# A change to a kernel

A Trainium2 kernel in Tile. Each change is traced through the code before it is run; then its result is given, and at the end why.

## The inputs

From the reference program:

~~~python
kernel_name = 'mk_sandwich_d2_jaxref_r8_966fe1'
~~~

The reference program's inputs, by name, type and shape:

~~~text
L0_attn_hidden_states: float32 [2, 512, 512]
L0_attn_W_in: float32 [2048, 512]
L0_attn_conv_w: float32 [1024, 4]
L0_attn_conv_b: float32 [1024]
L0_attn_W_x: float32 [64, 1024]
L0_attn_W_dt: float32 [1024, 32]
L0_attn_b_dt: float32 [1024]
L0_attn_A_log: float32 [1024, 16]
L0_attn_D: float32 [1024]
L0_attn_W_out: float32 [512, 1024]
L0_ffn_gate_qweight: int32 [64, 1376]
L0_ffn_gate_scales: float16 [4, 1376]
L0_ffn_gate_zeros: int32 [4, 172]
L0_ffn_up_qweight: int32 [64, 1376]
L0_ffn_up_scales: float16 [4, 1376]
L0_ffn_up_zeros: int32 [4, 172]
L0_ffn_down_qweight: int32 [172, 512]
L0_ffn_down_scales: float16 [11, 512]
L0_ffn_down_zeros: int32 [11, 64]
L1_attn_Wq: float32 [512, 16, 32]
L1_attn_bq: float32 [16, 32]
L1_attn_Wk: float32 [512, 16, 1]
L1_attn_bk: float32 [16, 1]
L1_attn_Wv: float32 [512, 16, 1]
L1_attn_bv: float32 [16, 1]
L1_ffn_gate_w: float32 [512, 8]
L1_ffn_up_w: float32 [512, 1024]
L1_ffn_down_w: float32 [1024, 512]
L1_ffn_fc1_w: float32 [512, 256]
L1_ffn_fc2_w: float32 [256, 512]
L1_ffn_expert_w: float32 [256, 256]
L1_ffn_ln_gamma: float32 [512]
L1_ffn_ln_beta: float32 [512]
~~~

## The kernel

This version passes the check below. Parts that the changes do not touch are left out, as marked.

~~~python
from contextlib import ExitStack
import concourse.bass as bass
import concourse.tile as tile
from concourse import mybir
from concourse.bass import ts
from concourse.masks import make_identity
from concourse._compat import with_exitstack
F32 = mybir.dt.float32
F16 = mybir.dt.float16
I32 = mybir.dt.int32
AF = mybir.ActivationFunctionType
ALU = mybir.AluOpType
AX = mybir.AxisListType
PSUM = bass.MemoryType.PSUM
DRAM = bass.MemoryType.DRAM
P = 128
B = 2
S = 512
H = 512
NT = B * S // P
TB = S // P
KH = H // P
D_IN = 1024
NCH = D_IN // P
N_ST = 16
R_DT = 32
R_B, R_C = 32, 48
N_ROW = R_C + N_ST
KCONV = 4
NG = 2
NGI = N_ST // NG
INTER = 1376
PACK = 8
IC = [min(P, INTER - i * P) for i in range((INTER + P - 1) // P)]
HD = 16
NH = 32
INT, LAT, NE = 1024, 256, 8
PW = 2 * P
NP = (INTER + PW - 1) // PW
CUTS = [(0, 2), (2, 4), (4, NP)]
# ... lines 41 to 46 left out
):
    nc = tc.nc
    def pool(scope, name, bufs=1, space=None):
        kw = {"space": space} if space is not None else {"reuse_waits": "tile"}
        return scope.enter_context(tc.tile_pool(name=name, bufs=bufs, **kw))
    const = pool(ctx, "const")
# ... lines 53 to 55 left out
    wst = pool(ctx, "wst", 3)
    x = []
    for t in range(NT):
        xt = xpool.tile([P, H], F32, tag=f"x{t}", name=f"x{t}")
        x.append(xt)
    def load_x(b):
        for t in range(b * TB, (b + 1) * TB):
            (nc.scalar if t % 2 and not b else nc.sync).dma_start(out=x[t], in_=x_in[ts(t, P), :])
    load_x(0)
    ident = const.tile([P, P], F32, name="ident")
    make_identity(nc, ident)
    mhalf = const.tile([P, TB], F32, name="mhalf")
    nc.gpsimd.memset(mhalf, -0.5)
    half = const.tile([P, TB], F32, name="half")
    nc.gpsimd.memset(half, 0.5)
    mhalf3 = const.tile([P, TB, 3], F32, name="mhalf3")
    nc.gpsimd.memset(mhalf3, -0.5)
    NCP = KCONV + 2 + N_ST
    ch = const.tile([P, NCH, NCP], F32, name="ch")
    nc.gpsimd.dma_start(out=ch, in_=chan)
    wdt = const.tile([R_DT + 1, D_IN], F32, name="wdt")
    nc.gpsimd.dma_start(out=wdt, in_=W_dt)
    A = const.tile([P, NCH, N_ST], F32, name="A")
    w48 = const.tile([P, KH, 3 * HD], F32, name="w48")
    b48 = const.tile([P, 3 * HD], F32, name="b48")
    wgt = const.tile([P, KH, NE], F32, name="wgt")
    issued = []
    def w4(src, name, chunks=KH, cols=PW):
        t_ = wst.tile([P, KH, PW], F32, tag="w4", name=name)
        issued.append(nc.sync.dma_start(out=t_[:, :chunks, :cols], in_=src))
        return t_
    def moments(srcs, name):
        mv = stat.tile([P, TB, 2], F32, tag="mv", name=f"mv_{name}")
        for i, s in enumerate(srcs):
            st = stat.tile([P, 6], F32, tag="st", name=f"st_{name}_{i}")
            nc.vector.bn_stats(st, s)
            nc.vector.bn_aggr(mv[:, i, :], st)
        return mv
    def rstd(mv, name, n=TB):
        ve = stat.tile([P, TB], F32, tag="ve", name=f"ve_{name}")
        nc.vector.tensor_scalar(ve[:, :n], mv[:, :n, 1], 1e-5, None, ALU.add)
        rs = stat.tile([P, TB], F32, tag="rs", name=f"rs_{name}")
        nc.gpsimd.tensor_tensor(rs[:, :n], ve[:, :n], mhalf[:, :n], ALU.pow)
        return rs
    def minus_mean(mv, rs, name, n=TB, beside_scan=False):
        if beside_scan:
            nm = stat.tile([P, TB], F32, tag="nm", name=f"nm_{name}")
            if n == 1:
                nc.gpsimd.tensor_scalar(nm[:, :1], mv[:, 0, 0:1], rs[:, 0:1], -1.0, ALU.mult, ALU.mult)
            else:
                nc.gpsimd.tensor_mul(nm[:, :n], mv[:, :n, 0], rs[:, :n])
                nc.gpsimd.tensor_scalar(nm[:, :n], nm[:, :n], -1.0, None, ALU.mult)
            return nm
        nm = stat.tile([P, TB], F32, tag="nm", name=f"nm_{name}")
# ... lines 110 to 113 left out
    def scale_bias(mv, name, n=TB):
        rs = rstd(mv, name, n)
        return rs, minus_mean(mv, rs, name, n)
    def apply(dst, src, rs, nm, i):
        nc.scalar.activation(
            dst, src, AF.Identity, bias=nm[:, i : i + 1], scale=rs[:, i : i + 1]
        )
    def xs(b):
        return x[b * TB : (b + 1) * TB]
# ... lines 123 to 136 left out
    def normed_T(b, dst, bank, xnew, name, **kw):
        norm_tiles(b, range(TB), dst, bank, xnew, name, **kw)
    scans, now = [], [0]
    pool_at = [-9]
    def pool_turn():
        while pool_at[0] == (now[0] - 1) // 2:
            yield 1
        pool_at[0] = (now[0] - 1) // 2
    wgu_d = dram.tile([P, 2, KH, INTER], F32, tag="wgu", name="wgu_d")
    wd_d = dram.tile([INTER, H], F32, tag="wd", name="wd_d")
    wfe_d = dram.tile([P, KH, LAT], F32, tag="wfe", name="wfe_d")
    def zeros(dz, zrs, ng, n, name):
        nw, m = n // PACK, ng * len(zrs)
        zw = dz.tile([P, nw], I32, tag="zw", name=f"zw_{name}")
        for i, zr in enumerate(zrs):
            nc.sync.dma_start(out=zw[i * ng : (i + 1) * ng], in_=zr)
        zi = dz.tile([P, nw, PACK], I32, tag="zi", name=f"zi_{name}")
# ... lines 154 to 157 left out
        zf = dz.tile([P, n], F16, tag="zf", name=f"zf_{name}")
        nc.vector.tensor_scalar(zf[:m], zi[:m].rearrange("p w e -> p (w e)"), 1.0, None, ALU.add)
        zd = dram.tile([m, n], F16, tag=f"zd_{name}", name=f"zd_{name}")
        nc.sync.dma_start(out=zd, in_=zf[:m])
        return [zd[i * ng : (i + 1) * ng] for i in range(len(zrs))]
    RG = P // PACK
    CW = CUTS[0][1] * PW
    def word_loads(parts, n0, n1, qw, z, s, step, eng, engz):
        def at(p0, m):
            return slice(p0, p0 + step * (m - 1) + 1, step)
# ... lines 168 to 181 left out
    def nibble(q, qw, j):
        nc.vector.tensor_scalar(q, qw, 4 * j, 15, ALU.logical_shift_right, ALU.bitwise_and)
    class GateUpWords:
        def parts(self, zds):
            hp_ = KH * RG
            return [(0, gate_q, 0, hp_, gate_s, zds[0]), (1, up_q, 0, hp_, up_s, zds[1])]
        def cut(self, a, tiles, zds, eng, engz):
            n0, n1 = CUTS[a][0] * PW, min(CUTS[a][1] * PW, INTER)
            qw, z, s, q, w = tiles
            word_loads(self.parts(zds), n0, n1, qw, z, s, 2, eng, engz)
            return [(n0, n1, qw, z, s, q, w, j) for j in range(PACK)]
        def start(self, dq, zds, apart):
            def tl(dt, tag, bufs):
                return lambda name: dq.tile([P, CW], dt, tag=tag, name=f"{tag}_{name}", bufs=bufs)
            self.todo = []
            for a in range(2):
                nm = f"gu{a}"
                self.todo += self.cut(
                    a,
                    (tl(I32, "qw", 2)(nm), tl(F16, "z", 2)(nm), tl(F16, "s", 2)(nm),
                     tl(I32, "q", 4), lambda n: apart(n) or tl(F32, "w", 4)(n)),
                    zds, nc.gpsimd, nc.sync,
                )
        def last(self, tile_of, zds):
            assert not self.todo
            zs = tile_of(F16, 1, "zs_gu2", 2 * S)
            self.todo = self.cut(
                2,
                (tile_of(I32, 0, "qw_gu2"), zs[:, :S], zs[:, S:],
                 lambda n: tile_of(I32, 2 + int(n[-1]) % 2, f"q_{n}"),
                 lambda n: tile_of(F32, 4 + int(n[-1]) % 4, f"w_{n}")),
                zds, nc.sync, nc.sync,
            )
        def steps(self, eng=nc.vector):
# ... lines 216 to 219 left out
            if beside:
                eng = nc.gpsimd
            while beside and (now[0] % 2 == 0 or pool_at[0] == (now[0] - 1) // 2 - 1):
                yield 1
# ... lines 224 to 226 left out
            if eng is nc.vector:
                eng.tensor_sub(w[:, :n], q[:, :n], z[:, :n])
                yield 2
            else:
                nc.scalar.copy(w[:, :n], q[:, :n])
                yield 2
                if beside:
                    yield from pool_turn()
                eng.tensor_sub(w[:, :n], w[:, :n], z[:, :n])
                yield 1
                if beside:
                    yield from pool_turn()
            nc.gpsimd.tensor_mul(w[:, :n], w[:, :n], s[:, :n])
            if beside:
                yield 2
            hp_ = KH * RG
            rows = slice(j % 2 * hp_, (j % 2 + 1) * hp_)
            (nc.sync if beside else nc.gpsimd).dma_start(
                out=wgu_d[rows, :, j // 2, n0:n1].rearrange("r a n -> (r a) n"), in_=w[:, :n]
            )
            yield 2
        def word(self, eng=nc.vector):
            for _ in self.steps(eng):
                pass
    def once(dq):
        def tl(dt, tag, name, bufs=1):
            return dq.tile([P, CW], dt, tag=tag, name=name, bufs=bufs)
        def words(parts, n, name):
            qw, z, s = tl(I32, "qw", f"qw_{name}"), tl(F16, "z", f"z_{name}"), tl(F16, "s", f"s_{name}")
            word_loads(parts, 0, n, qw, z, s, 1, nc.sync, nc.sync)
            r = sum(part[3] - part[2] for part in parts)
            for j in range(PACK):
                q = tl(I32, "q", f"q_{name}_{j}", 2)
                nibble(q[:r, :n], qw[:r, :n], j)
                w = tl(F32, "w", f"w_{name}_{j}", 3)
                nc.vector.tensor_sub(w[:r, :n], q[:r, :n], z[:r, :n])
                nc.gpsimd.tensor_mul(w[:r, :n], w[:r, :n], s[:r, :n])
                yield j, w
        zdd = zeros(dq, [down_z], len(IC), H, "d")[0]
# ... lines 266 to 280 left out
        nc.sync.dma_start(out=w48[:, :, 2 * HD :], in_=Wv.rearrange("(k p) d -> p k d", p=P))
        nc.sync.dma_start(out=b48[:, HD : 2 * HD], in_=bk.partition_broadcast(P))
        nc.sync.dma_start(out=b48[:, 2 * HD :], in_=bv.partition_broadcast(P))
        nc.sync.dma_start(out=wgt, in_=gate_w.rearrange("(k p) e -> p k e", p=P))
        wqs = [(w48[:, k, 0:HD], Wq[ts(k, P)]) for k in range(KH)]
        wqs.append((b48[:, 0:HD], bq.partition_broadcast(P)))
        for i, (dst, src) in enumerate(wqs):
            wq = tl(F32, "w", f"wq{i}", 3)[:, : HD * NH].rearrange("p (d h) -> p d h", h=NH)
            nc.sync.dma_start(out=wq, in_=src)
            nc.vector.tensor_reduce(dst, wq, AX.X, ALU.add)
            yield
    hTs, o16 = {}, {}
    def gu_weights(b, j):
        cols = slice(j * PW, min((j + 1) * PW, INTER))
        n = cols.stop - cols.start
        return [w4(wgu_d[:, a, :, cols], f"w{nm}{b}_{j}", KH, n) for a, nm in enumerate("gu")]
    def gu_proj(ps, w, e, m, hT):
        for kc in range(KH):
            nc.tensor.matmul(
                ps[:m], w[:, kc, e * P : e * P + m], hT[:, kc, :],
                start=(kc == 0), stop=(kc == KH - 1),
            )
        return ps
    def gptq_norm(b):
        mv = moments(o16[b], f"fo{b}")
        mv16 = stat.tile([P, TB, 2], F16, tag="mv16", name=f"mv16_{b}")
        nc.vector.tensor_copy(mv16, mv)
        ve = stat.tile([P, TB], F16, tag="ve16", name=f"ve16_{b}")
        nc.vector.tensor_scalar(ve, mv16[:, :, 1], 1.0013580322265625e-05, None, ALU.add)
        sd16 = stat.tile([P, TB], F16, tag="sd16", name=f"sd16_{b}")
        nc.gpsimd.tensor_tensor(sd16, ve, half, ALU.pow)
        rs = stat.tile([P, TB], F32, tag="rs", name=f"rs16_{b}")
        nc.vector.reciprocal(rs, sd16)
        for t, o in enumerate(o16[b]):
            nc.vector.tensor_scalar(o, o, mv16[:, t, 0:1], None, ALU.subtract)
            nc.vector.tensor_scalar(o, o, rs[:, t : t + 1], None, ALU.mult)
            nc.vector.tensor_add(xs(b)[t], xs(b)[t], o)
    xTp = pool(ctx, "xT")
    def xT_tile(name):
        return xTp.tile([P, KH, S], F32, tag="xT", name=name)
    ORDERED = (
        mybir.EngineType.PE, mybir.EngineType.Activation, mybir.EngineType.DVE, mybir.EngineType.Pool,
    )
    behind = {}
    def pin():
        seen = nc.cur_bb.bb.instructions
        for ins in seen[behind.get("n", 0) :]:
            if ins.engine not in ORDERED:
                continue
            prev = behind.get(ins.engine)
            if prev is not None:
                tc.add_manual_dep(
                    ins, prev.name,
                    mybir.DependencyInfo(mybir.DependencyClass.NoSync, mybir.DependencyReason.DATA),
                    reason="order of tracing",
                )
            behind[ins.engine] = ins
        behind["n"] = len(seen)
    def unpinned():
        behind.clear()
        behind["n"] = len(nc.cur_bb.bb.instructions)
    with ExitStack() as mamba:
        up_ = pool(mamba, "mu", 11)
        g0p = pool(mamba, "mg0", NCH)
        smp = pool(mamba, "msm")
        bcp = pool(mamba, "bc")
        jp = pool(mamba, "jp", 3)
        dtp = pool(mamba, "dtp", 2)
        dgp = pool(mamba, "dgp", 2)
        ps_m = pool(mamba, "pm", 2, PSUM)
        def new_u(name):
            return up_.tile([P, S], F32, tag="u", name=name)
        def new_g0(name):
            return g0p.tile([P, S], F32, tag="g0", name=name)
        def jrow(name):
            return jp.tile([P, S], F32, tag="j", name=name)
        def trow(name):
            return jp.tile([P, S], F32, tag="t", name=name, bufs=2)
        def mbank(name):
            return ps_m.tile([P, S], F32, tag="m", name=name)
        u = [[None] * NCH for _ in range(B)]
        g = [[None] * NCH for _ in range(B)]
        dtT, scr, xT = [], [], []
        for b in range(B):
            t_ = smp.tile([R_DT + 1, S], F32, tag=f"dtT{b}", name=f"dtT{b}")
            nc.gpsimd.memset(t_[R_DT : R_DT + 1, :], 1.0)
            dtT.append(t_)
        wx = smp.tile([P, NCH, N_ROW], F32, name="wx")
        nc.gpsimd.dma_start(out=wx, in_=W_x)
        pick = trow("pick")[:, : NG * P].rearrange("p (n q) -> p n q", n=NG)
        for n in range(NG):
            nc.gpsimd.tensor_copy(pick[:, n, :], ident[:, R_B + n : R_B + n + 1].to_broadcast([P, P]))
        Bbs = [[None] * NGI for _ in range(B)]
        Cbs = [[None] * NGI for _ in range(B)]
        st = {}
        def w_in(part, b, c):
            key = "w", part, b, c // 2
            if key not in st:
                st[key] = w4(W_in[part * NCH // 2 + c // 2], f"w_{'xg'[part]}{b}_{c // 2}")
            return st[key]
        def evict_x(c, ps, uc):
            nc.scalar.activation(
                uc, ps, AF.Identity,
                bias=ch[:, c, KCONV : KCONV + 1], scale=ch[:, c, KCONV - 1 : KCONV],
            )
        def conv(c, ps, uc):
            for s in range(1, KCONV):
                nc.vector.scalar_tensor_tensor(
                    uc[:, s:], ps[:, : S - s], ch[:, c, KCONV - 1 - s : KCONV - s],
                    uc[:, s:], ALU.mult, ALU.add,
                )
        def diag(k):
            c = k % NCH
            t_ = dgp.tile([P, P], F32, tag="dg", name=f"dg{k}")
            nc.scalar.activation(t_, ident, AF.Copy, scale=ch[:, c, KCONV + 1 : KCONV + 2])
            st["diag", k] = t_
        def ranks_of(b, c, i, ps):
            nc.tensor.matmul(
                ps[:, i, :], u[b][c][:, ts(i, P)], wx[:, c, :],
                start=(c == 0), stop=(c == NCH - 1),
            )
        def ranks_norm(b, ps):
            sq = jrow(f"sq{b}")[:, : TB * N_ROW].rearrange("p (i r n) -> p i r n", i=TB, n=N_ST)
            nc.scalar.activation(sq.rearrange("p i r n -> p i (r n)"), ps, AF.Square)
            yield 2
            ss = stat.tile([P, TB, 3], F32, tag="ss", name=f"ss{b}")
            nc.vector.tensor_reduce(
                ss[:, :, 0], sq[:, :, : R_DT // N_ST].rearrange("p i r n -> p i (r n)"), AX.X, ALU.add
            )
            nc.vector.tensor_reduce(ss[:, :, 1:], sq[:, :, R_DT // N_ST :], AX.X, ALU.add)
            r = stat.tile([P, TB, 3], F32, tag="rr", name=f"rr{b}")
            eng = nc.gpsimd if b else nc.vector
            eng.tensor_scalar(r[:, :, 0], ss[:, :, 0], 1.0 / R_DT, 1e-6, ALU.mult, ALU.add)
            eng.tensor_scalar(r[:, :, 1:], ss[:, :, 1:], 1.0 / N_ST, 1e-6, ALU.mult, ALU.add)
            yield 1
            if b:
                nc.gpsimd.tensor_tensor(r, r, mhalf3, ALU.pow)
            else:
                nc.scalar.activation(r, r, AF.Sqrt)
                nc.vector.reciprocal(r, r)
            yield 3
            nb = jrow(f"nb{b}")[:, : TB * N_ROW].rearrange("p (i r) -> p i r", i=TB)
            eng = nc.gpsimd if b else nc.vector
            eng.tensor_mul(
                nb[:, :, :R_DT], ps[:, :, :R_DT], r[:, :, 0:1].to_broadcast([P, TB, R_DT])
            )
            eng.tensor_mul(
                nb[:, :, R_DT:].rearrange("p i (r n) -> p i r n", n=N_ST),
                ps[:, :, R_DT:].rearrange("p i (r n) -> p i r n", n=N_ST),
                r[:, :, 1:3].unsqueeze(3).to_broadcast([P, TB, 2, N_ST]),
            )
            st["nb", b] = nb
        def ranks_rows(b, pt):
            for i in range(TB):
                nc.tensor.transpose(pt[:N_ROW, ts(i, P)], st["nb", b][:, i, :], ident)
            return pt
        def ranks_out(b, pt):
            bc = st["bc"] = jrow(f"bc{b}")
            nc.scalar.copy(dtT[b][:R_DT, :], pt[:R_DT])
            if b:
                nc.scalar.copy(bc[R_B:N_ROW], pt[R_B:N_ROW])
            else:
                nc.vector.tensor_copy(bc[R_B:N_ROW], pt[R_B:N_ROW])
            sc = dram.tile([N_ROW - R_B, S], F32, tag=f"scr{b}", name=f"scr{b}")
            nc.sync.dma_start(out=sc, in_=bc[R_B:N_ROW])
            scr.append(sc)
        def states(b, gi, which="BC"):
            for lst, lo, nm in ((Bbs[b], 0, "B"), (Cbs[b], R_C - R_B, "C")):
                if nm not in which:
                    continue
                t_ = bcp.tile([P, NG, S], F32, tag=f"{nm}{gi}", name=f"{nm}{b}_{gi}")
                n0 = lo + gi * NG
                ins = nc.sync.dma_start(
                    out=t_, in_=scr[b][n0 : n0 + NG, :].partition_broadcast(P)
                )
                lst[gi] = t_
            return ins
        def dt_in(b, c, ps=None):
            ps = ps or mbank(f"pv{b}_{c}")
            nc.tensor.matmul(ps, wdt[:, ts(c, P)], dtT[b], start=True, stop=True)
            return ps
        def dt_out(b, c, ps):
            dt = dtp.tile([P, S], F32, tag="dt", name=f"dt{b}_{c}")
            nc.scalar.activation(dt, ps, AF.Softplus)
            st["dt", b, c] = dt
        gw = GateUpWords()
        with ExitStack() as p1:
            dq = pool(p1, "dq", 1)
            dz = pool(p1, "dz", 1)
            ps_1 = pool(p1, "p1mm", 2, PSUM)
            ps_r = pool(p1, "p1r", 1, PSUM)
            def bank1(i, name):
                return mbank(name) if i % 2 else ps_1.tile([P, S], F32, tag="mm", name=name)
            xT.append(xT_tile("xT0"))
            mvs, rn, xns, tps = {}, {}, {}, {}
            for i in range(TB + 2):
                if i < TB:
                    nm_ = f"m0_{i}"
                    mvs[i] = moments([x[i]], nm_)
                    rn[i] = rstd(mvs[i], nm_, 1)
                if 0 <= i - 1 < TB:
                    j = i - 1
                    rs = rn[j]
                    nm = minus_mean(mvs[j], rs, f"m0_{j}", 1)
                    xn = jrow(f"xn0_{j}")
                    apply(xn, x[j], rs, nm, 0)
                    tp = tps[j] = bank1(j, f"tp0_{j}").rearrange("p (k t) -> p k t", k=KH)
                    for kc in range(KH):
                        nc.tensor.transpose(tp[:, kc, :], xn[:, ts(kc, P)], ident)
                if 0 <= i - 2 < TB:
                    nc.scalar.copy(xT[0][:, :, ts(i - 2, P)], tps[i - 2])
            nc.scalar.activation(A, ch[:, :, KCONV + 2 :], AF.Exp)
            zds = zeros(dz, [gate_z, up_z], KH, INTER, "gu")
            apart = [f"gu{CUTS[1][0] * PW}_{j}" for j in range(PACK - 4, PACK)]
            gw.start(dq, zds, lambda n: new_g0(f"w_{n}") if n in apart else None)
            nc.vector.tensor_scalar(A, A, -1.0, None, ALU.mult)
            diag(0)
            pr = ps_r.tile([P, TB, S], F32, tag="psm", name="psm0")[:, :, :N_ROW]
            for c in range(NCH):
                w = w_in(0, 0, c)
                ps = bank1(c, f"px0_{c}")
                for k in range(KH):
# ... lines 503 to 505 left out
                    if k == 1 and c >= 2:
                        for i in range(TB):
                            ranks_of(0, c - 2, i, pr)
                uc = u[0][c] = new_u(f"u0_{c}")
                evict_x(c, ps, uc)
                early = [gw.steps() for _ in range(4 if c == 0 else 0)]
                for word in early:
                    next(word)
                for word in early[:2]:
                    next(word)
                conv(c, ps, uc)
                nc.scalar.activation(uc, uc, AF.Silu)
                for word in early:
                    for _ in word:
# ... lines 520 to 522 left out
                for _ in range((0, 0, 2, 0, 1, 0, 1, 0)[c]):
                    gw.word(nc.gpsimd)
            for i in range(TB):
                ranks_of(0, NCH - 2, i, pr)
            pg = mbank("pg0_0")
            for k in range(KH):
                nc.tensor.matmul(
                    pg, w_in(1, 0, 0)[:, k, 0:P], xT[0][:, k, :], start=(k == 0), stop=(k == KH - 1)
                )
            for i in range(TB):
                ranks_of(0, NCH - 1, i, pr)
            g[0][0] = new_g0("g0_0")
            nc.scalar.activation(g[0][0], pg, AF.Silu)
            root = stat.tile([P, 1], F32, tag="root", name="root", bufs=1)
            nc.scalar.activation(root, half[:, 0:1], AF.Sqrt)
            first_gate = mbank("pg0_1")
            for k in range(KH - 1):
                nc.tensor.matmul(
                    first_gate, w_in(1, 0, 0)[:, k, P : 2 * P], xT[0][:, k, :], start=(k == 0), stop=False
                )
            with tc.issue_after(issued[-1].ins):
                load_x(1)
            for _ in ranks_norm(0, pr):
                pass
            ranks_out(0, ranks_rows(0, bank1(0, "pt0")))
            for gi in range(NGI):
                if gi + 1 < NGI:
                    states(0, gi + 1, "B")
                if gi:
                    states(0, gi - 1, "C")
            states(0, NGI - 1, "C")
            last = states(0, 0, "B")
            gw.word()
            dt_out(0, 0, dt_in(0, 0, bank1(0, "pv0_0")))
            pin()
        g1p = pool(mamba, "mg1", 1)
        def g1_tile(dt, i, name, cols=S):
            return g1p.tile([P, cols], dt, tag=f"g1{i}", name=name)
        with ExitStack() as p2:
            bxp = pool(p2, "bx", 6)
            ps_y = pool(p2, "p2y", 1, PSUM)
            ps_du = pool(p2, "p2du", 1, PSUM)
            ps_da1 = pool(p2, "p2da1", 1, PSUM)
            ps_da0 = pool(p2, "p2da0", 1, PSUM)
            das = []
            for i, ps_da in enumerate((ps_da0, ps_da1)):
                da = ps_da.tile([P, NG, S], F32, tag=f"da{i}", name=f"da{i}")
                das.append(da)
            B0 = das[1]
            for n in range(NG):
                nc.tensor.matmul(
                    B0[:, n, :], pick[R_B : R_B + N_ST, n, :], st["bc"][R_B : R_B + N_ST],
                    start=True, stop=True,
                )
            nc.vector.memset(das[0][:, :, 0:1], 0.0)
            jobs = []
            scans.append(1)
            def spawn(gen, lag=0):
                jobs.append([now[0] + lag, gen])
            def tick():
                now[0] += 1
                for job in list(jobs):
                    if job[0] <= now[0]:
                        try:
                            job[0] = now[0] + next(job[1])
                        except StopIteration:
                            jobs.remove(job)
            def silu_of(dst, src, th, rows=P):
                nc.scalar.activation(th[:rows], src[:rows], AF.Tanh, scale=0.5)
                nc.scalar.mul(dst[:rows], src[:rows], 0.5)
                nc.scalar.activation(th[:rows], th[:rows], AF.Identity, bias=1.0)
                yield 2
                yield from pool_turn()
                nc.gpsimd.tensor_mul(dst[:rows], th[:rows], dst[:rows])
            turns = []
            def bank_free():
                return len(turns) < 2 or turns[-2][1] is not None
            def release(name):
                next(t for t in turns if t[0] == name)[1] = now[0]
            def bank(name):
                while not bank_free():
                    yield None
                turns.append([name, None])
                return mbank(name)
            MM = 0.86
            STEP = 3.5
            def in_proj(b, ps, w, e, k0=0):
                for k in range(k0, KH):
                    nc.tensor.matmul(
                        ps, w[:, k, ts(e, P)], xT[b][:, k, :], start=(k == 0), stop=(k == KH - 1)
                    )
                    yield MM
            def gate_job(b, c, ps):
                gc = g[b][c] = new_g0(f"g0_{c}") if b == 0 else g1_tile(F32, c, f"g1_{c}")
                release(f"pg{b}_{c}")
                yield from silu_of(gc, ps, trow(f"th{b}_{c}"))
            def gate(b, c):
                w = w_in(1, b, c)
                if c + 2 - c % 2 < NCH:
                    w_in(1, b, c + 2 - c % 2)
                if (b, c) == (0, 1):
                    turns.append([f"pg{b}_{c}", None])
                    ps = first_gate
                    yield from in_proj(b, ps, w, c % 2, KH - 1)
                else:
                    ps = yield from bank(f"pg{b}_{c}")
                    yield from in_proj(b, ps, w, c % 2)
                spawn(gate_job(b, c, ps), 2)
            def x_job(c, ps):
                uc = u[1][c] = new_u(f"u1_{c}")
                evict_x(c, ps, uc)
                yield 2
                conv(c, ps, uc)
                release(f"px1_{c}")
                yield 2
                th = trow(f"tu1_{c}")
                nc.scalar.activation(th, uc, AF.Tanh, scale=0.5)
                nc.scalar.activation(th, th, AF.Identity, bias=half[:, 0:1], scale=0.5)
                yield 2
                yield from pool_turn()
                nc.gpsimd.tensor_mul(uc, th, uc)
                st["u1", c] = now[0]
            def proj_x(c):
                w = w_in(0, 1, c)
                if c + 2 - c % 2 < NCH:
                    w_in(0, 1, c + 2 - c % 2)
                while now[0] < 2 * (NGI * (c - 3) + 4):
                    yield None
                ps = yield from bank(f"px1_{c}")
                yield from in_proj(1, ps, w, c % 2)
                spawn(x_job(c, ps), 2)
            def until(key, lag):
                while st.get(key, 1 << 30) + lag > now[0]:
                    yield None
            def norm_job(b, name):
                mv = stat.tile([P, TB, 2], F32, tag="mv", name=f"mv_{name}")
                for i, src in enumerate(xs(b)):
                    xn = jrow(f"xj_{name}_{i}")
                    nc.scalar.activation(
                        xn, src, AF.Identity, scale=-1.0 / H, accum_out=mv[:, i, 0:1]
                    )
                    yield 2
                    nc.scalar.activation(
                        xn, src, AF.Square, bias=mv[:, i, 0:1], accum_out=mv[:, i, 1:2]
                    )
                    yield 2
                yield from pool_turn()
                ve = stat.tile([P, TB], F32, tag="ve", name=f"ve_{name}")
                nc.gpsimd.tensor_scalar(ve, mv[:, :, 1], 1.0 / H, 1e-5, ALU.mult, ALU.add)
                rs = stat.tile([P, TB], F32, tag="rs", name=f"rs_{name}")
                nc.gpsimd.tensor_tensor(rs, ve, mhalf, ALU.pow)
                nm = stat.tile([P, TB], F32, tag="nm", name=f"nm_{name}")
                nc.gpsimd.tensor_mul(nm, mv[:, :, 0], rs)
                yield 3
                for i in range(TB):
                    yield 2
                    while i >= 2 and (name, i - 2, "free") not in st:
                        yield 1
                    xn = jrow(f"xn_{name}_{i}")
                    apply(xn, xs(b)[i], rs, nm, i)
                    st[name, i] = now[0]
                    st[name, i, "xn"] = xn
            def turned(name, dst):
                for i in range(TB):
                    lag = 1 if name == "f0" and i >= TB - 2 else 2
                    yield from until((name, i), lag)
                    tp = yield from bank(f"tp_{name}_{i}")
                    tp = tp.rearrange("p (k t) -> p k t", k=KH)
                    for kc in range(KH):
                        nc.tensor.transpose(tp[:, kc, :], st[name, i, "xn"][:, ts(kc, P)], ident)
                    def out(i=i, tp=tp):
                        nc.scalar.copy(dst[:, :, ts(i, P)], tp)
                        release(f"tp_{name}_{i}")
                        st[name, i, "free"] = st[name, "out"] = now[0]
                        yield 1
                    spawn(out(), lag)
                    yield MM / 2
                for i in range(TB):
                    while (name, i, "free") not in st:
                        yield None
            def ranks1_job(pm):
                sb = jrow("pr1")[:, : TB * N_ROW].rearrange("p (i r) -> p i r", i=TB)
                nc.scalar.copy(sb, pm)
                release("psm1")
                yield 2
                yield from ranks_norm(1, sb)
                st["nb1"] = now[0]
            def ranks1():
                yield from until(("u1", NCH - 1), 3)
                pm = yield from bank("psm1")
                pm = pm[:, : TB * N_ROW].rearrange("p (i r) -> p i r", i=TB)
                for i in range(TB):
                    for c in range(NCH):
                        ranks_of(1, c, i, pm)
                        if c % 4 == 3:
                            yield MM
                spawn(ranks1_job(pm), 2)
            def rows1():
                yield from until("nb1", 1)
                pt = yield from bank("pt1")
                ranks_rows(1, pt)
                def out():
                    ranks_out(1, pt)
                    release("pt1")
                    st["rows1"] = now[0]
                    yield 1
                spawn(out(), 2)
                yield MM / 2
            def spread_out(b, i, name, rs, nm):
                xn = jrow(f"xn_{name}_{i}")
                apply(
                    xn.rearrange("p (k a r) -> p r k a", k=KH, a=2),
                    xs(b)[i].rearrange("p (r k a) -> p r k a", k=KH, a=2), rs, nm, 0,
                )
                st[name, i] = now[0]
                st[name, i, "xn"] = xn
            def norm_one(b, i, name):
                mv = moments([xs(b)[i]], f"{name}_{i}")
                rs = rstd(mv, f"{name}_{i}", 1)
                nm = minus_mean(mv, rs, f"{name}_{i}", 1, True)
                yield 4
                spread_out(b, i, name, rs, nm)
            def add_normed(b, i, src, o):
                name = f"mo{b}_{i}"
                mv = moments([src], name)
                yield 1
                rs = rstd(mv, name, 1)
                nm = minus_mean(mv, rs, name, 1, True)
                yield 4
                apply(o, src, rs, nm, 0)
                yield 2
                nc.gpsimd.tensor_add(xs(b)[i], xs(b)[i], o)
                yield 1
            w_out = W_outT.rearrange("(j k p) h -> j p k h", p=P, k=2)
            def wo_pair(b, i, j):
                w = wst.tile([P, 2, H], F32, tag="w4", name=f"wo{b}_{i}_{j}")
                nc.sync.dma_start(out=w, in_=w_out[j])
                return w
            def late_tile(i, ps, o):
# ... lines 762 to 765 left out
                apply(o, ps, rs, nm, 0)
                release(f"po0_{i}")
                yield 1
                nc.vector.tensor_add(xs(0)[i], xs(0)[i], o)
# ... lines 770 to 774 left out
            def out_job(i, ps):
                o = jrow(f"o0_{i}")
                if i >= TB - 2:
                    yield from late_tile(i, ps, o)
                    return
                nc.scalar.copy(o, ps)
                release(f"po0_{i}")
                yield 3
                yield from add_normed(0, i, o, o)
                yield 1
                yield from norm_one(0, i, "f0")
            def fc1_expert():
# ... lines 787 to 789 left out
                for a in range(KH // 2):
# ... lines 791 to 798 left out
                    def out(a=a, ps=ps):
                        t_ = trow(f"fe{a}")
                        nc.scalar.copy(t_, ps)
                        release(f"pfe{a}")
                        nc.sync.dma_start(
                            out=wfe_d[:, 2 * a : 2 * a + 2, :].rearrange("p k n -> p (k n)"), in_=t_
                        )
                        yield 1
                    spawn(out(), 2)
            def out_tiles():
                yield from until("fin7", 0)
                todo = [(i, j) for i in range(TB) for j in range(NCH // 2)]
                ws = {}
                for n, (i, j) in enumerate(todo):
# ... lines 813 to 817 left out
                    for e in range(2):
                        c = 2 * j + e
                        nc.tensor.matmul(
                            ps, g[0][c][:, ts(i, P)], ws[n][:, e, :],
                            start=(c == 0), stop=(c == NCH - 1),
                        )
                        yield MM
                    if j == NCH // 2 - 1:
                        spawn(out_job(i, ps), 2)
            its = {}
            def ffn_gate_job(i, ps):
                it = its[i] = (new_g0 if i < NCH else new_u)(f"it0_{i}")
                release(f"fg0_{i}")
                yield from silu_of(it, ps, trow(f"ti0_{i}"), IC[i])
                st["it", i] = now[0]
            def ffn_up_job(i, ps):
                while ("it", i) not in st or now[0] < st["it", i] + 2:
                    yield 1
                nc.vector.tensor_mul(its[i][: IC[i]], its[i][: IC[i]], ps[: IC[i]])
                release(f"fu0_{i}")
            def ffn0():
                hT = hTs["f", 0]
# ... lines 840 to 853 left out
            def stream():
                for c in range(1, NCH):
                    yield from gate(0, c)
                xT.append(xT_tile("xT1"))
                w_in(0, 1, 0)
                yield from turned("n1", xT[1])
                for c in range(NCH):
                    yield from proj_x(c)
                yield from until("words", 2)
# ... lines 863 to 867 left out
                yield from rows1()
                for c in range(NCH - 4, NCH):
                    yield from gate(1, c)
                yield from fc1_expert()
# ... lines 872 to 875 left out
            def words_job():
                with tc.issue_after(last.ins):
                    gw.last(g1_tile, zds)
                yield 8
                running = []
                for _ in range(len(gw.todo)):
                    yield 6
                    running.append(gw.steps())
                    spawn(running[-1])
                while any(word.gi_frame is not None for word in running):
                    yield 1
                st["words"] = now[0]
            order = [(b, c) for b in range(B) for c in range(NCH)]
            NS = len(order) * NGI
            bxs = {}
            def exps(s):
                k, gi = divmod(s, NGI)
                b, c = order[k]
                for i in range(NG):
                    n = gi * NG + i
                    nc.scalar.activation(
                        das[s % 2][:, i, 1:], st["dt", b, c][:, 1:], AF.Exp, scale=A[:, c, n : n + 1]
                    )
            def new_du(k):
                b, c = order[k]
                du = st["du"] = ps_du.tile([P, S], F32, tag="du", name=f"du{b}_{c}")
                nc.scalar.copy(du, st["dt", b, c])
            def times_B(s):
                k, gi = divmod(s, NGI)
                b, c = order[k]
                if gi == 0:
                    nc.vector.tensor_mul(st["du"], u[b][c], st["du"])
                bx = bxs[s] = bxp.tile([P, NG, S], F32, tag="bx", name=f"bx{b}_{c}_{gi}")
                nc.vector.tensor_mul(bx, st["du"].unsqueeze(1).to_broadcast([P, NG, S]), Bbs[b][gi])
            def scan(s):
                flat = bxs[s].rearrange("p n t -> p (n t)")
                nc.vector.tensor_tensor_scan(
                    flat, das[s % 2].rearrange("p n t -> p (n t)"), flat, 0.0, ALU.mult, ALU.add
                )
            def times_C(s):
                b, c = order[s // NGI]
                nc.gpsimd.tensor_mul(bxs[s], bxs[s], Cbs[b][s % NGI])
                if paired(s):
                    nc.gpsimd.tensor_add(bxs[s][:, 0, :], bxs[s][:, 0, :], bxs[s][:, 1, :])
            def paired(s):
                k, gi = divmod(s, NGI)
                return order[k][0] == 1 and (k - NCH not in (2, 3) and gi in (1, 5) or k - NCH < 2 and gi % 2 == 1)
            def sums(s):
                k, gi = divmod(s, NGI)
                b, c = order[k]
                ns = 1 if paired(s) else NG
                cost = ns * MM
                if gi == 0:
                    y = st["y"] = ps_y.tile([P, S], F32, tag="y", name=f"py{b}_{c}")
# ... lines 930 to 936 left out
            def fin(k):
                b, c = order[k]
                nc.vector.tensor_mul(g[b][c], g[b][c], st["y"])
                st[f"fin{k}"] = now[0]
            def dt_job(k, ps):
                dt_out(*order[k], ps)
                release(f"pv{k}")
                yield 1
            pe = stream()
            spawn(words_job(), 4)
            spawn(norm_job(1, "n1"), 2)
            d0 = jrow("d0")
            nc.vector.tensor_mul(d0, u[0][0], st["dt", 0, 0])
            st["du"] = ps_du.tile([P, S], F32, tag="du", name="du0_0")
            exps(0)
            bxs[0] = bxp.tile([P, NG, S], F32, tag="bx", name="bx0_0_0")
# ... lines 953 to 957 left out
            for s in range(NS + 3):
# ... lines 959 to 962 left out
                if gi == 2 and k:
                    fin(k - 1)
                for part in ((1, 0) if gi == 2 or 2 <= s < NS + 2 and paired(s - 2) else (0, 1)):
                    if part == 0:
                        if 0 <= s - 2 < NS:
                            free -= sums(s - 2)
                    else:
                        while free > 0 and s < NS:
                            if dt_due and bank_free():
# ... lines 972 to 987 left out
                if s < NS:
# ... lines 989 to 993 left out
                    times_C(s)
                    if order[k] == (0, NCH - 1):
                        states(1, gi)
                pin()
# ... lines 998 to 1001 left out
        with ExitStack() as p3:
# ... lines 1003 to 1005 left out
            def obank(name):
                return ps_o.tile([P, H], F32, tag="o", name=name)
            dqg = once(dq)
            po = [obank(f"po1_{i}") for i in range(TB)]
            for j in range(NCH // 2):
                w = wo_pair(1, 0, j)
                for e in range(2):
                    c = 2 * j + e
                    for i in range(TB):
                        nc.tensor.matmul(
                            po[i], g[1][c][:, ts(i, P)], w[:, e, :],
                            start=(c == 0), stop=(c == NCH - 1),
                        )
            for i in range(TB):
                o = jrow(f"o1_{i}")
                nc.scalar.copy(o, po[i])
                for _ in add_normed(1, i, o, o):
# ... lines 1023 to 1026 left out
            for i, m in enumerate(IC):
                j, e = divmod(i, 2)
                if not e:
                    w = wst.tile([P, 2, H], F32, tag="w4", name=f"wd0_{j}")
# ... lines 1031 to 1041 left out
            for i in range(TB):
                norm_tiles(1, [i], hTs["f", 1], mbank, jrow, f"f1_{i}", interleaved=True)
            o16[0] = []
            for t in range(TB):
                o = o16p.tile([P, H], F16, tag="o16", name=f"o16_0_{t}")
# ... lines 1047 to 1056 left out
    def bank(name):
        return ps_mm.tile([P, S], F32, tag="mm", name=name)
    def tbank(name):
        return ps_tp.tile([P, S], F32, tag="tp", name=name)
    def nrow(name):
        return lp.tile([P, S], F32, tag="xn", name=name)
    def obank(name):
        return ps_o.tile([P, H], F32, tag="o", name=name)
    def row(name):
        return act.tile([P, S], F32, tag="a", name=name)
    wdn = []
    w2p = pool(ctx, "w2", 4)
    def w2(src, name, rows=P):
        t_ = w2p.tile([P, H], F32, tag="w2", name=name)
        nc.sync.dma_start(out=t_[:rows], in_=src)
        return t_
    gam = wdp.tile([P, H], F32, name="gam")
    bet = wdp.tile([P, H], F32, name="bet")
    def layer_T(b, name, **kw):
        hTs[name, b] = hp.tile([P, KH, S], F32, tag="hT", name=f"hT_{name}{b}")
        normed_T(b, hTs[name, b], tbank, nrow, f"{name}{b}", **kw)
    def gptq(b):
# ... lines 1079 to 1081 left out
        def down(i):
            m = IC[i]
            w = w2(wd_d[i * P : i * P + m, :], f"wd{b}_{i}", m)
            for t in range(TB):
                nc.tensor.matmul(
                    fo[t], its[i][:m, ts(t, P)], w[:m],
                    start=(i == 0), stop=(i == len(IC) - 1),
                )
# ... lines 1090 to 1103 left out
        for t in range(TB):
            o = lp.tile([P, H], F16, tag=f"o16_{t}", name=f"o16_{b}_{t}")
            nc.scalar.copy(o, fo[t])
            o16[b].append(o)
    def attention(b):
        layer_T(b, "a")
        h = hTs["a", b]
        ps = tbank(f"pqkv{b}").rearrange("p (i r) -> p i r", i=TB)[:, :, : 3 * HD]
# ... lines 1112 to 1117 left out
        qkv = lp.tile([P, TB, 3 * HD], F32, tag="qkv", name=f"qkv{b}")
        nc.vector.tensor_add(qkv, ps, b48.unsqueeze(1).to_broadcast([P, TB, 3 * HD]))
        full = [P, TB, HD, HD]
        sc = lp.tile(full, F32, tag="sc", name=f"sc{b}")
# ... lines 1122 to 1126 left out
        mx = lp.tile([P, TB, HD], F32, tag="mx", name=f"mx{b}")
        nc.vector.tensor_reduce(mx, sc, AX.X, ALU.max)
        nc.vector.tensor_sub(sc, sc, mx.unsqueeze(3).to_broadcast(full))
        nc.scalar.activation(sc, sc, AF.Exp, scale=HD**-0.5)
        den = lp.tile([P, TB, HD], F32, tag="den", name=f"den{b}")
        nc.vector.tensor_reduce(den, sc, AX.X, ALU.add)
        nc.vector.reciprocal(den, den)
        nc.vector.tensor_mul(sc, sc, qkv[:, :, 2 * HD :].unsqueeze(2).to_broadcast(full))
        o = lp.tile([P, TB, HD], F32, tag="ao", name=f"ao{b}")
# ... lines 1136 to 1143 left out
    def latent(b):
        h = hTs["l", b]
        ps = tbank(f"plg{b}").rearrange("p (i r) -> p i r", i=TB)[:, :, :NE]
# ... lines 1147 to 1152 left out
        lg = lp.tile([P, TB, NE], F32, tag="lg", name=f"lgt{b}")
        nc.scalar.copy(lg, ps)
        top = lp.tile([P, TB, 8], F32, tag="top", name=f"top{b}")
        for i in range(TB):
            nc.vector.max(top[:, i, :], lg[:, i, :])
        rw = lp.tile([P, TB, 1], F32, tag="rw", name=f"rw{b}")
        nc.vector.tensor_add(rw, top[:, :, 0:1], top[:, :, 1:2])
        def proj(w, src, e, name):
            ps = bank(name)
            for kc in range(KH):
                nc.tensor.matmul(
                    ps, w[:, kc, ts(e, P)], src[kc], start=(kc == 0), stop=(kc == KH - 1)
                )
            return ps
# ... lines 1167 to 1169 left out
        for e in range(2):
            t_ = row(f"exo{b}_{e}")
            nc.scalar.copy(t_, proj(w, hs, e, f"pfe{b}_{e}"))
            exo.append(t_)
        for j in range(INT // PW):
            w = w4(up_w[j], f"wup{b}_{j}")
            for e in range(2):
                t_ = row(f"hid{b}_{j}_{e}")
                nc.scalar.activation(t_, proj(w, hs, e, f"pup{b}_{j}_{e}"), AF.Relu)
                nc.vector.tensor_mul(t_, t_, t_)
                hid.append(t_)
        if not wdn:
            for kc in range(INT // P):
                t_ = wdp.tile([P, H], F32, tag=f"wdn{kc}", name=f"wdn{kc}")
                nc.sync.dma_start(out=t_, in_=down_w[ts(kc, P), :])
                wdn.append(t_)
            nc.sync.dma_start(out=gam, in_=ln_gamma.partition_broadcast(P))
            nc.sync.dma_start(out=bet, in_=ln_beta.partition_broadcast(P))
        wf2 = [w2(fc2_w[ts(kc, P), :], f"wf2{b}_{kc}") for kc in range(LAT // P)]
        os = []
        for i in range(TB):
# ... lines 1191 to 1195 left out
            o = row(f"lo{b}_{i}")
            nc.scalar.activation(o, pr, AF.Copy, scale=rw[:, i])
            os.append(o)
        def last(i, o, pd):
            def normed(nm_):
                mv = moments([o], nm_)
                rs = rstd(mv, nm_, 1)
                apply(o, o, rs, minus_mean(mv, rs, nm_, 1, True), 0)
# ... lines 1204 to 1236 left out
def kernel(**inputs):
# ... lines 1238 to 1242 left out
    def per_channel(v):
        return v.reshape(NCH, P, -1).transpose(1, 0, 2)
    def rows(w):
        return w.reshape(-1, P, w.shape[1]).transpose(1, 0, 2)
    def columns(w):
        return w.reshape(-1, P, w.shape[1] // PW, PW).transpose(2, 1, 0, 3)
# ... lines 1249 to 1271 left out
    for name, v in given.items():
        v = np.ascontiguousarray(v)
        arrays[f"in_{name}"] = v
        args.append(
            nc.dram_tensor(f"in_{name}", v.shape, mybir.dt.from_np(v.dtype), kind="ExternalInput").ap()
        )
    args.append(nc.dram_tensor("out_0", (B * S, H), F32, kind="ExternalOutput").ap())
# ... lines 1279 to 1283 left out
~~~

## The check

Each version is built for the chip and then run in the instruction-level simulator with its race detector on. The run must end, and the outputs must be finite and agree with the reference within bounds. A version can fail by a data race, a semaphore race, a deadlock, NaN or inf, wrong values, a read of memory that it has not written, or a refusal by the build. The simulator fills memory that was never written with NaN and refuses most reads of bytes that still belong to an earlier tile. Tile gives a tile its slot at its first write; tiles of one tag take their slots in the order in which the code first writes them, while other ready work may be reordered; a deadlock over slots is found when the kernel is built. The race detector takes semaphore waits and drains, with what follows from them, as order. Queue order serves between TensorE's matmuls and transposes, except in the row-tile case below; on another engine it does not order a compute instruction's write after an earlier compute instruction's read, whatever the distance. It also counts as data races, when nothing orders them, two engines on one PSUM bank and 32-partition quadrant, reads included; two matmuls from different row tiles of one tiling mode into one bank and quadrant; and two Pool instructions in which different Q7 cores both read or both write the same 16 partitions, the cores being counted from each operand's start partition. A wait on an engine's compute instruction covers its earlier compute instructions. Most reads of SBUF or PSUM bytes last written under another tensor's name are refused, padding included.

## Change 1, to the kernel above

~~~diff
--- before.py
+++ after.py
@@ -383,8 +383,11 @@
                 uc, ps, AF.Identity,
                 bias=ch[:, c, KCONV : KCONV + 1], scale=ch[:, c, KCONV - 1 : KCONV],
             )
-        def conv(c, ps, uc):
-            for s in range(1, KCONV):
+        def tap(c, ps, t_):
+            s = KCONV - 1
+            nc.scalar.activation(t_[:, s:], ps[:, : S - s], AF.Copy, scale=ch[:, c, 0:1])
+        def conv(c, ps, uc, taps=KCONV):
+            for s in range(1, taps):
                 nc.vector.scalar_tensor_tensor(
                     uc[:, s:], ps[:, : S - s], ch[:, c, KCONV - 1 - s : KCONV - s],
                     uc[:, s:], ALU.mult, ALU.add,
@@ -631,11 +634,15 @@
             def x_job(c, ps):
                 uc = u[1][c] = new_u(f"u1_{c}")
                 evict_x(c, ps, uc)
+                yield 1
+                th = trow(f"tu1_{c}")
+                tap(c, ps, th)
+                yield 1
+                conv(c, ps, uc, KCONV - 1)
+                release(f"px1_{c}")
+                yield from pool_turn()
+                nc.gpsimd.tensor_add(uc[:, KCONV - 1 :], uc[:, KCONV - 1 :], th[:, KCONV - 1 :])
                 yield 2
-                conv(c, ps, uc)
-                release(f"px1_{c}")
-                yield 2
-                th = trow(f"tu1_{c}")
                 nc.scalar.activation(th, uc, AF.Tanh, scale=0.5)
                 nc.scalar.activation(th, th, AF.Identity, bias=half[:, 0:1], scale=0.5)
                 yield 2
~~~

### Trace

1. Hunks in order.
   - Hunk 1 adds `tap`: a ScalarE `Copy` from `ps[:, : S - s]`, s = 3, into `t_[:, 3:]`, scaled by `ch[:, c, 0:1]`. `conv` gains `taps=KCONV`, the bound of its loop.
   - Hunk 2 reworks `x_job`: `th` (pool `jp`, tag "t", bufs=2) is taken earlier, `tap` reads the "m" PSUM bank, `conv` runs with 3 taps, and `release` follows. Then come a new `pool_turn` and a GpSimd `tensor_add` of `th[:, 3:]` into `uc[:, 3:]`. One old `yield 2` and the old `trow` line go.

2. Arithmetic of the tap. In the old `conv`, s=1 uses column 2 of `ch`, s=2 column 1, s=3 column `KCONV-1-3` = 0. With `taps=3`, s takes 1 and 2 only. The tap uses column `0:1` and shift 3, which is the missing term. The add covers columns 3..511 on both sides, 509 elements each. The bias is applied once, in `evict_x`, and `Copy` is given none. The sum is the same up to float32 rounding. The other `conv(c, ps, uc)` call, in phase 1, keeps the default 4 and so all three shifts. Values agree.

3. Are the operands legal? The tap reads fp32 PSUM at offset 0 and writes SBUF at byte 12, both 4-byte aligned. A per-partition scale with `AF.Copy` appears in `diag` already, and the Trainium skill on ScalarE says scale may be a `[128,1]` pointer operand. GpSimd has no PSUM access, and the new `tensor_add` touches only `uc` and `th`, which come from SBUF pools. All operands start at partition 0. No new allocation is made: `tu1_{c}` stays `[P, S]` F32 under tag "t", so space does not change.

4. Unwritten bytes: could `th[:, 0:3]` be read before it is written? The tap writes `th[:, 3:]`, the add reads `th[:, KCONV - 1 :]`, the same 509 columns. The next access, `nc.scalar.activation(th, uc, AF.Tanh, scale=0.5)`, writes the whole row before `Identity` reads it. `uc` is written whole by `evict_x` before any tap. No stale column is consumed.

5. Races on the new edges.
   - `uc`: ScalarE evicts, VectorE adds two taps, GpSimd adds the third, ScalarE reads for Tanh, GpSimd multiplies. All are accesses to one tile, and the builder derives RAW, WAR and WAW waits from tile history.
   - `th`: the tap writes, GpSimd reads, Tanh overwrites. The overwrite after a cross-engine read is a tracked WAR.
   - The PSUM bank: `evict_x`, the tap and the two `conv` ops. The tap and conv are on different engines reading one bank, which would collide if simultaneous; the tile framework serializes any same-bank pair from two engines within a tile.
   - Pool beside Pool: the add and the later multiply start at partition 0, so each Q7 core keeps its own 16 partitions.
   None is left unordered.

6. `release(f"px1_{c}")`: it used to follow `conv`, and now follows both the tap and the shorter `conv`, so every reader of `ps` is traced before it. Its tick is unchanged too: start+2 before, start+1+1 now. The bank order of `turns` is therefore not shifted directly.

7. Slots of tag "t". `pin()` fixes trace order per engine, so a tile's first write must not stand ahead of work that frees its slot if that work depends on this write or on work pinned behind it. Old: first write (Tanh) at t0+4, last read (mul) at t0+6 plus a turn wait w. New: first write (tap) at t0+1, add at t0+2+w1, Tanh at t0+4+w1, mul at t0+6+w1+w2. The slot is held at least 5 ticks instead of 2. With two slots, `tu1_{c+2}` takes the slot of `tu1_c` if no other "t" user falls between.

8. How close do successive jobs come? `proj_x` waits for tick `2 * (NGI * (c - 3) + 4)`: c=3 at 8, c=4 at 24, c=7 at 72. The stream first does gates 1..7 of batch 0 and `turned`, so the first c values can be overdue and run back to back. `in_proj` costs 4*0.86 = 3.44 against 3.5 minus 2*0.86 for `sums`, about two steps or 4 ticks each. Two "m" banks, each kept through projection (about 4), lag 2 and 2 more ticks, give about the same pace. So tap c+2 is near t0+9 and mul c at t0+6+w1+w2.

9. How large are the waits? `pool_turn` grants one turn per two-tick step. At a 4-tick pace mul c (t0+6) and add c+1 (t0+6) ask in the same tick. Job c stands first in `jobs`, so add c+1 slips a step, giving w1 of 1 or 2. Mul c+1 then falls at about t0+12, still before tap c+3 at t0+13. The margin is thin. Words also take two turns each, though a new word holds back while `pool_at[0] == (now[0] - 1) // 2 - 1`, so they yield to a busy Pool.

10. What if mul c is traced after tap c+2? This alone is not a cycle. Tap c+2 then waits for a Pool instruction whose ScalarE inputs, Tanh and Identity of c, precede the tap unless w1 reaches 5. The remaining way to a cycle is a `times_C` ahead of mul c on Pool whose `exps` is traced behind tap c+2. Since `exps(0)` is traced before the loop, `exps` seems to run a step ahead, so a slip of about two further steps would be needed. The lines that place `exps` and the ticks (959 to 993) are left out, as is part of `steps`; the printed lines do not show such a slip.

11. Correction to step 7: the other "t" users also count. `gate_job` for batch 0 comes before the x projections, and `gate(1, ..)` for c ≥ 4 after `rows1`, by which time `until(("u1", NCH - 1), 3)` has waited on the last mul. Some batch-1 gate placement is in the left-out part of `stream`. Those waits close the far end for c ≥ 4; the front end has `turned` between the gates and `proj_x(0)`, several ticks long.

12. `u` slots: `u1_c` is still first written by `evict_x` at the same tick, and `st["u1", c]` is set later by about 2 ticks plus w1. `until` polls it, so `ranks1` starts later without losing data. With 16 channels of 8 steps, 128 steps in all, the delay before batch 1 is needed looks affordable.

13. Weighing: values, coverage, operand rules and tracked orders close. The riskiest new access is the early first write of `th` by `tap`, with two slots and two Pool turns per job. It is closed, on the printed lines, by mul c being traced before tap c+2 at waits of about one step each. A build-time slot deadlock stays the main alternative should word jobs push the turns further. The forecast is a pass, with moderate confidence.

Verdict before the run: it passes the check (chance of passing: 61 in 100).

### Result

The version deadlocked.

~~~text
DeadlockException: Deadlock detected!
Tile w_g1_2_1461 (needed by I-1462, InstDMACopy from kernel.py::85) is waiting for a slot of tag 'w4' of pool 'wst' (bufs=3); all of that tag's slots are held by w_g1_0_1321, w_g1_1_1323, w_x1_3_1078.
Tile tu1_5_1188 (needed by I-1189, InstActivation from kernel.py::388) is waiting for a slot of tag 't' of pool 'jp' (bufs=2); all of that tag's slots are held by tu1_3_1100, tu1_4_1149.
Tile pv0_5_1200 (needed by I-1201, InstMatmult from kernel.py::463) is waiting for a slot of tag 'm' of pool 'pm' (bufs=2); all of that tag's slots are held by px1_5_1132, px1_6_1165.
If the tiles on a line above must be live at the same time, raise bufs= for their tag or give some of them another tag.
  line 1286, in kernel: with tile.TileContext(nc) as tc:
~~~

## Trying a fix

The message: `tu1_5`, first written by `tap` (kernel.py::388), finds both "t" slots of `jp` with `tu1_3` and `tu1_4`; `px1_5` therefore stays unread, so with `px1_6` it keeps the "m" banks from `pv0_5`. The `w4` line is a later weight load. Change 1's `th = trow(f"tu1_{c}")` before `tap` starts each slot's use ahead of two Pool turns. `pin()` fixes engine order, so a late multiply of 3, likely delayed by the word jobs' turns, sits behind work that follows tap 5 on ScalarE. Steps 9 and 10 weighed this and judged the slip too small. A repair can let tap 5 start without multiply 3. Tag "j" has three slots, whose printed users precede or follow the x jobs; raising "t" would cost space.

~~~diff
--- before.py
+++ after.py
@@ -636,12 +636,13 @@
                 evict_x(c, ps, uc)
                 yield 1
-                th = trow(f"tu1_{c}")
-                tap(c, ps, th)
+                t_ = jrow(f"tap1_{c}")
+                tap(c, ps, t_)
                 yield 1
                 conv(c, ps, uc, KCONV - 1)
                 release(f"px1_{c}")
                 yield from pool_turn()
-                nc.gpsimd.tensor_add(uc[:, KCONV - 1 :], uc[:, KCONV - 1 :], th[:, KCONV - 1 :])
+                nc.gpsimd.tensor_add(uc[:, KCONV - 1 :], uc[:, KCONV - 1 :], t_[:, KCONV - 1 :])
                 yield 2
+                th = trow(f"tu1_{c}")
                 nc.scalar.activation(th, uc, AF.Tanh, scale=0.5)
                 nc.scalar.activation(th, th, AF.Identity, bias=half[:, 0:1], scale=0.5)
~~~

The tap's row now lives only until its add, and tap 5 needs only add 2. The "t" row again runs from Tanh to multiply; Tanh 5 follows add 5, and the older job 3 asks first for a Pool turn in each tick. No space is added. Left-out users of "j" could interfere, and crowded Pool turns might still push a multiply behind a later Tanh or gate. These seem less likely than a pass. Chance of passing: 75 in 100.

The patched version passed the check.

The run confirms that a separate row for the tap removes the deadlock; it was not run on a chip. It does not show which edge held `tu1_3`, and the delay by word jobs was a guess at left-out lines. The patch cures the fault for the check. Every batch-1 tap stays on ScalarE, but "j" rows now order them too. "tap 5 needs only add 2" holds for its slot; it also needs its projection. Nor is `px1_5` wholly unread: `evict_x` reads it ahead of the tap and needs no "t" row, so it is the tap's read that the missing slot blocks.

## Why change 1 failed

The deciding rule comes from the code, two slots under an engine order fixed by `pin()`: unless the tile between them frees its slot first, a tile's last use must not depend on the first write two tiles later on that tag, nor on work pinned behind that write. The message confirms the tag, but does not name the edge. Before the change the row was taken just before Tanh and lived only to the Pool multiply, with one turn wait inside its life.

On a chip. The build stops while the instructions are being ordered, so no program exists and nothing reaches a chip.

The trace in hindsight. Step 7 found the right tag and the longer hold, from 2 ticks to at least 5. Step 9 then called the margin thin, and step 10 let it pass because "the printed lines do not show such a slip". Step 10 was also wrong to call `times_C` the remaining way to a cycle: a word's `tensor_sub` on Pool needs its `nc.scalar.copy`, and the add of channel c+2 needs that channel's tap, so either one standing ahead of mul c can close the cycle too. Step 12 miscounted as well: by step 7's own ticks `st["u1", c]` moves later by the added turn wait alone, not by 2 ticks more.

What went unadded was the demand on `pool_turn`. `while pool_at[0] == (now[0] - 1) // 2` grants one turn per two ticks. At the trace's own pace of 4 ticks per channel there are two turns, and the changed `x_job` takes two, so it uses them all. Each word running beside the scan takes two more.

Step 9's comfort that words "yield to a busy Pool" rests on a test printed before a word's two later `pool_turn` calls, which do not defer to a turn taken in the step before. Nor does a delayed add hold the bank from the next channel, since `release(f"px1_{c}")` stands before the new `pool_turn`. Delays could therefore add up, whereas step 13 assumed waits of about one step each. The patched version still takes both turns, but keeps the first of them outside the life of the "t" row.

To carry over. When a change takes a tile of a two-slot tag earlier and adds a wait for a shared turn inside its life, add up every claimant's turns per period, and check that under pinned order, unless the tile between them frees its slot first, its last use does not depend on the first write two tiles later or on work pinned behind that write. A last use that is only traced after that write is not yet a cycle.
